# A change to a kernel

A Trainium2 kernel in raw Bass. Each change is traced through the code before it is run; then its result is given, and at the end why.

## The inputs

From the reference program:

~~~python
kernel_name = 'mk_conv_preact_d1_conv_nchw384_6276e6'
_drawn_inputs = setup_inputs
def setup_inputs(seed: int = 0):
    np.random.seed(seed)
    _w = jnp.asarray
    def _rec_inputs():
        import jax
        import jax.numpy as jnp
        _gk = jax.random.key(seed)
        x = -0.0001476 + 0.9999 * jax.random.normal(jax.random.fold_in(_gk, 1), (32, 384, 56, 56), jnp.float32)
        return x
    x = _rec_inputs()
    def _L0_conv_setup():
        import jax, jax.numpy as jnp
        import numpy as np
        C = 384
        def dwconv(x, w, pad_h, pad_w, stride=(1, 1)):
            return jax.lax.conv_general_dilated(x, w, window_strides=stride, padding=((pad_h, pad_h), (pad_w, pad_w)), dimension_numbers=('NCHW', 'OIHW', 'NCHW'), feature_group_count=C)
        key = jax.random.key(seed)
        ks = jax.random.split(key, 12)
        f = lambda k, shape: jax.random.normal(k, shape, dtype=jnp.float32) * 0.05
        return {'x': jax.random.normal(ks[0], (32, C, 56, 56), dtype=jnp.float32), 'w77': f(ks[1], (C, 1, 7, 7)), 'b77': f(ks[2], (C,)), 'w53': f(ks[3], (C, 1, 5, 3)), 'b53': f(ks[4], (C,)), 'w35': f(ks[5], (C, 1, 3, 5)), 'b35': f(ks[6], (C,)), 'w7w': f(ks[7], (C, 1, 1, 7)), 'w7h': f(ks[8], (C, 1, 7, 1)), 'w5w': f(ks[9], (C, 1, 1, 5)), 'w5h': f(ks[10], (C, 1, 5, 1))}
    _L0_conv_all = _L0_conv_setup()
    _L0_conv_in = {k: v for k, v in _L0_conv_all.items() if k in ('w77', 'b77', 'w53', 'b53', 'w35', 'b35', 'w7w', 'w7h', 'w5w', 'w5h', )}
    del _L0_conv_all
    return {
        "x": x,
        "L0_conv_w77": _L0_conv_in["w77"],
        "L0_conv_b77": _L0_conv_in["b77"],
        "L0_conv_w53": _L0_conv_in["w53"],
        "L0_conv_b53": _L0_conv_in["b53"],
        "L0_conv_w35": _L0_conv_in["w35"],
        "L0_conv_b35": _L0_conv_in["b35"],
        "L0_conv_w7w": _L0_conv_in["w7w"],
        "L0_conv_w7h": _L0_conv_in["w7h"],
        "L0_conv_w5w": _L0_conv_in["w5w"],
        "L0_conv_w5h": _L0_conv_in["w5h"],
    }
def setup_inputs(seed=0):
    import zlib
    import numpy as np
    out = dict(_drawn_inputs(seed))
    spreads = {}
    factors = {'L0_conv_w7w': 3.654, 'L0_conv_w7h': 3.761, 'L0_conv_w5w': 4.756, 'L0_conv_w5h': 4.898}
    for name, (base, spread) in spreads.items():
        noise = np.random.default_rng([zlib.crc32(name.encode()), seed]).standard_normal(out[name].shape)
        drawn = base * np.exp(spread * noise) if base else spread * noise
        out[name] = jnp.asarray(drawn.astype(out[name].dtype))
    for name, factor in factors.items():
        out[name] = (out[name] * factor).astype(out[name].dtype)
    return out
~~~

## The kernel

This version passes the check below.

~~~python
import concourse.bass as bass
from concourse import mybir
from contextlib import ExitStack
def kernel_body(nc: bass.Bass, x, w77, b77, w53, b53, w35, b35, w7w, w7h, w5w, w5h, out):
    fp32 = mybir.dt.float32
    fp16 = mybir.dt.float16
    ALU = mybir.AluOpType
    ACT = mybir.ActivationFunctionType
    AX = mybir.AxisListType
    B, C, H, W = x.shape
    P = 128
    GROUPS = 32
    CG = C // GROUPS
    Q = P // B
    ROWS = H // Q
    PIX = ROWS * W
    TW = 8
    NT = W // TW
    KP = ROWS * TW
    PAD = 3
    TAPS = 2 * PAD + 1
    OW = TW + 2 * PAD
    OR = ROWS + 2 * PAD
    BAND = OR * OW
    HALF = ROWS // 2
    BANK = 512
    TS = P + B
    CB = C // P
    CHUNK = 4
    NCH = CG // CHUNK
    LOAD_AT = (4, 5, 6, 7)
    XRING = 3
    STAT = 448
    NSTAT = CG * PIX // STAT
    STAT_SLOTS = 7
    PER_SLOT = NSTAT // STAT_SLOTS
    EPS = 1e-5
    XSCALE = 256.0
    KSCALE = 16384.0
    taps_strip = nc.dram_tensor("taps_strip", [C * 2 * BAND + BAND], fp16, kind="Internal").ap()
    chan_dram = nc.dram_tensor("chan_dram", [2, C], fp32, kind="Internal").ap()
    stats_dram = nc.dram_tensor("stats_dram", [P, 3], fp32, kind="Internal").ap()
    ctx = ExitStack()
    with ctx:
        def sb(name, shape, dt):
            return ctx.enter_context(nc.sbuf_tensor(name, shape, dt))
        def sem(name):
            return ctx.enter_context(nc.semaphore(name))
        xin = sb("xin", [P, XRING, CG, PIX], fp32)
        xnorm = sb("xnorm", [P, 3, PIX], fp32)
        xT = sb("xT", [KP, 2, 2, NT * TS + B], fp16)
        band = sb("band", [KP, CG, 2, BAND], fp16)
        y = sb("y", [P, 2, PIX], fp32)
        chan = sb("chan", [P, 2, C], fp32)
        norm = sb("norm", [P, 2, 2], fp32)
        bns = sb("bns", [P, NSTAT, 6], fp32)
        triple = sb("triple", [P, 3], fp32)
        quad = sb("quad", [P, Q, 3], fp32)
        mv = sb("mv", [P, 2], fp32)
        tmp = sb("tmp", [P, 4], fp32)
        root = sb("root", [P, 1], fp32)
        pace = sb("pace", [P, 1], fp32)
        ident = sb("ident", [P, P], fp32)
        k77 = sb("k77", [P, CB, TAPS, TAPS], fp32)
        k53 = sb("k53", [P, CB, 5, 3], fp32)
        k35 = sb("k35", [P, CB, 3, 5], fp32)
        k7w = sb("k7w", [P, CB, 7], fp32)
        k7h = sb("k7h", [P, CB, 7], fp32)
        k5w = sb("k5w", [P, CB, 5], fp32)
        k5h = sb("k5h", [P, CB, 5], fp32)
        tail = sb("tail", [1, BAND], fp16)
        bia = sb("bia", [P, 3, CB], fp32)
        outer7 = sb("outer7", [P, CB, 7, 7], fp32)
        outer5 = sb("outer5", [P, CB, 5, 5], fp32)
        kabs = sb("kabs", [P, CB, TAPS * TAPS], fp32)
        kmax = sb("kmax", [P, CB], fp32)
        krec = sb("krec", [P, CB], fp32)
        chcol = sb("chcol", [P, 2, CB], fp32)
        strip = sb("strip", [P, CB, 2, BAND], fp16)
        tps = ctx.enter_context(nc.psum_tensor("tps", [P, 2, 2 * BANK], fp32))
        cps = ctx.enter_context(nc.psum_tensor("cps", [P, 2, 2, BANK], fp32))
        weights_loaded = sem("weights_loaded")
        strip_zeroed = sem("strip_zeroed")
        ident_zeroed = sem("ident_zeroed")
        ident_ready = sem("ident_ready")
        setup_step = sem("setup_step")
        strip_ready = sem("strip_ready")
        chcol_ready = sem("chcol_ready")
        strip_saved = sem("strip_saved")
        chan_saved = sem("chan_saved")
        chan_loaded = sem("chan_loaded")
        x_loaded = [sem(f"x_loaded{q}") for q in range(Q)]
        x_stored = [sem(f"x_stored{k}") for k in range(NCH)]
        band_loaded = [sem(f"band_loaded{k}") for k in range(NCH)]
        triple_ready = sem("triple_ready")
        triple_saved = sem("triple_saved")
        quad_loaded = sem("quad_loaded")
        stat_step = sem("stat_step")
        var_ready = sem("var_ready")
        root_ready = sem("root_ready")
        norm_ready = sem("norm_ready")
        xnorm_ready = sem("xnorm_ready")
        transposed = sem("transposed")
        lo_ready = sem("lo_ready")
        conv_done = sem("conv_done")
        y_ready = sem("y_ready")
        sum_done = sem("sum_done")
        hi_ready = sem("hi_ready")
        N_STAT_STEPS = 8
        def x_block(dram, g, q, k, chunk):
            return bass.AP(dram.tensor, (g * CG + k) * H * W + q * PIX,
                           [[C * H * W, B], [H * W, chunk], [1, PIX]])
        def x_slot(g, q, k, chunk):
            return xin[q * B:(q + 1) * B, bass.ds(g % XRING, 1), k:k + chunk, :]
        block = ctx.enter_context(nc.Block())
        @block.sync
        def _(sp):
            small = [(k77[:, :, :, :], w77, 49), (k53[:, :, :, :], w53, 15), (k35[:, :, :, :], w35, 15),
                     (k7w[:, :, :], w7w, 7), (k7h[:, :, :], w7h, 7), (k5w[:, :, :], w5w, 5), (k5h[:, :, :], w5h, 5),
                     (bia[:, 0, :], b77, 1), (bia[:, 1, :], b53, 1), (bia[:, 2, :], b35, 1)]
            for dst, src, n in small:
                sp.dma_start(dst, bass.AP(src.tensor, 0, [[CB * n, P], [1, CB * n]])).then_inc(weights_loaded, 16)
            sp.wait_ge(strip_ready, 1)
            sp.wait_ge(strip_zeroed, 1)
            sp.dma_start(bass.AP(taps_strip.tensor, 0, [[CB * 2 * BAND, P], [1, CB * 2 * BAND]]),
                         strip[:, :, :, :]).then_inc(strip_saved, 16)
            sp.dma_start(bass.AP(taps_strip.tensor, C * 2 * BAND, [[BAND, 1], [1, BAND]]),
                         tail[:, :]).then_inc(strip_saved, 16)
            def load_band(g, k):
                n = CHUNK * 2 * BAND
                sp.dma_start(band[:, k * CHUNK:(k + 1) * CHUNK, :, :].rearrange("p c a n -> p (c a n)"),
                             bass.AP(taps_strip.tensor, (g * CG + k * CHUNK) * 2 * BAND,
                                     [[OW, ROWS], [1, TW], [1, n]])).then_inc(band_loaded[k], 16)
            def share_triples(g):
                sp.wait_ge(triple_ready, g + 1)
                sp.dma_start(bass.AP(stats_dram.tensor, 0, [[3, Q], [3 * Q, B], [1, 3]]),
                             triple[:, :]).then_inc(triple_saved, 16)
            def fetch_quads(g):
                sp.wait_ge(triple_saved, (g + 1) * 16)
                sp.dma_start(quad[:, :, :].rearrange("p q v -> p (q v)"),
                             bass.AP(stats_dram.tensor, 0, [[0, Q], [3 * Q, B], [1, 3 * Q]])).then_inc(quad_loaded, 16)
            def store(g, k):
                sp.wait_ge(sum_done, g * CG + (k + 1) * CHUNK + 2)
                for q in (0, 2, 1, 3):
                    sp.dma_start(x_block(out, g, q, k * CHUNK, CHUNK), x_slot(g, q, k * CHUNK, CHUNK)).then_inc(x_stored[k], 16)
            sp.wait_ge(strip_saved, 32)
            for k in range(NCH):
                load_band(0, k)
            share_triples(0)
            fetch_quads(0)
            def steps(g, first):
                for k in range(NCH):
                    if k == 1:
                        share_triples(g + 1)
                    sp.wait_ge(conv_done, g * CG + (k + 1) * CHUNK + 2)
                    sp.wait_ge(band_loaded[k], (g + 1) * 16)
                    load_band(g + 1, k)
                    if k == 1:
                        fetch_quads(g + 1)
                    if not first:
                        sp.wait_ge(x_stored[k], g * (16 * Q))
                    store(g, k)
            steps(0, True)
            with sp.Fori(1, GROUPS - 1) as g:
                steps(g, False)
            for k in range(NCH):
                sp.wait_ge(x_stored[k], (GROUPS - 1) * (16 * Q))
                store(GROUPS - 1, k)
            for k in range(NCH):
                sp.wait_ge(x_stored[k], GROUPS * (16 * Q))
        @block.gpsimd
        def _(pool):
            nc.gpsimd.memset(ident[:, :], 0.0).then_inc(ident_zeroed, 1)
            nc.gpsimd.memset(tail[:, :], 0.0)
            nc.gpsimd.memset(strip[:, :, :, :], 0.0).then_inc(strip_zeroed, 1)
            pool.wait_ge(ident_zeroed, 1)
            nc.gpsimd.affine_select(out=ident[:, :], in_=ident[:, :], compare_op=ALU.not_equal, fill=1.0,
                                    base=0, pattern=[[-1, P]], channel_multiplier=1).then_inc(ident_ready, 1)
            nc.gpsimd.memset(xT[:, :, :, :], 0.0).then_inc(conv_done, 2)
            pool.wait_ge(conv_done, 2)
            nc.gpsimd.memset(y[:, 0, 0:1], 0.0).then_inc(sum_done, 2)
            with pool.Fori(0, GROUPS) as g:
                for i in range(CG):
                    pool.wait_ge(y_ready, g * CG + i + 3)
                    xs = xin[:, bass.ds(g % XRING, 1), i, :].rearrange("p a n -> p (a n)")
                    nc.gpsimd.tensor_tensor(xs, xs, y[:, i % 2, :], ALU.add).then_inc(sum_done, 1)
        @block.scalar
        def _(act):
            def load(g, q, k, chunk):
                act.dma_start(x_slot(g, q, k, chunk), x_block(x, g, q, k, chunk)).then_inc(x_loaded[q], 16)
            def normalise(g, i, slot):
                xs = xin[:, bass.ds(g % XRING, 1), i, :].rearrange("p a (h t w) -> p (a h) t w", h=ROWS, w=TW)
                nrm = norm[:, bass.ds(g % 2, 1), :].rearrange("p a n -> p (a n)")
                tiles = xnorm[:, slot, ::-1].rearrange("p (t h w) -> p h t w", h=ROWS, w=TW)
                nc.scalar.activation(tiles, xs, ACT.Identity, bias=nrm[:, 1:2],
                                     scale=nrm[:, 0:1]).then_inc(xnorm_ready, 1)
            def high(slot):
                dst = xT[:, slot, 0, B:].rearrange("p (t c) -> p t c", c=TS)[:, :, 0:P]
                src = tps[0:KP, slot, 0:NT * P].rearrange("p (t c) -> p t c", c=P)
                nc.scalar.activation(dst, src, ACT.Copy).then_inc(hi_ready, 1)
            for k in range(0, CG, CHUNK):
                for q in (0, 2, 1, 3):
                    if k:
                        act.wait_ge(x_loaded[q], 16 * (k // CHUNK))
                    load(0, q, k, CHUNK)
            for q in (0, 2, 1, 3):
                act.wait_ge(x_loaded[q], 16 * NCH)
                load(1, q, 0, CG)
            act.wait_ge(chcol_ready, 1)
            act.dma_start(bass.AP(chan_dram.tensor, 0, [[CB, P], [C, 2], [1, CB]]), chcol[:, :, :]).then_inc(chan_saved, 16)
            def standard_deviation(g):
                act.wait_ge(var_ready, g + 1)
                nc.scalar.activation(root[:, :], tmp[:, 0:1], ACT.Sqrt).then_inc(root_ready, 1)
            act.wait_ge(chan_saved, 16)
            act.dma_start(chan[:, :, :], bass.AP(chan_dram.tensor, 0, [[0, P], [1, 2 * C]])).then_inc(chan_loaded, 16)
            standard_deviation(0)
            act.wait_ge(norm_ready, 1)
            act.wait_ge(transposed, 3)
            normalise(0, 0, 0)
            normalise(0, 1, 1)
            act.wait_ge(transposed, 4)
            act.wait_ge(conv_done, 2)
            high(0)
            act.wait_ge(chan_loaded, 16)
            def load_ahead(g, q, first):
                if not first and q == 0:
                    for k in range(NCH):
                        act.wait_ge(x_stored[k], g * (16 * Q))
                act.wait_ge(x_loaded[q], (g + 2) * 16 + (NCH - 1) * 16)
                load(g + 2, q, 0, CG)
            def steps(g, first, last):
                for i in range(CG):
                    n = g * CG + i
                    if i in LOAD_AT and not (type(g) is int and g + 2 >= GROUPS):
                        load_ahead(g, LOAD_AT.index(i), first)
                    if i + 1 < CG or not last:
                        act.wait_ge(transposed, n + 5)
                        act.wait_ge(conv_done, n + 2)
                        high((i + 1) % 2)
                    if i + 2 < CG or not last:
                        act.wait_ge(transposed, n + 3)
                        if i + 2 < CG:
                            normalise(g, i + 2, (i + 2) % 3)
                        else:
                            act.wait_ge(norm_ready, g + 2)
                            normalise(g + 1, i + 2 - CG, (i + 2) % 3)
                    act.wait_ge(conv_done, n + 3)
                    act.wait_ge(sum_done, n + 1)
                    nc.scalar.activation(y[:, i % 2, :].rearrange("p (a n) -> p a n", a=2),
                                         cps[:, i % 2, :, 0:HALF * W], ACT.Identity,
                                         bias=chan[:, 1, bass.ds(n, 1)],
                                         scale=chan[:, 0, bass.ds(n, 1)]).then_inc(y_ready, 1)
                    if not last and i == STAT_SLOTS + 2:
                        standard_deviation(g + 1)
            steps(0, True, False)
            with act.Fori(1, GROUPS - 2) as g:
                steps(g, False, False)
            steps(GROUPS - 2, False, False)
            steps(GROUPS - 1, False, True)
        @block.vector
        def _(dve):
            done = [0]
            def link(ins):
                done[0] += 1
                ins.then_inc(setup_step, 1)
                dve.wait_ge(setup_step, done[0])
            nc.vector.memset(tmp[:, 0:1], 0.0).then_inc(lo_ready, 2)
            nc.vector.memset(tmp[:, 1:2], 0.0).then_inc(y_ready, 2)
            nc.vector.memset(tmp[:, 2:3], 0.0).then_inc(transposed, 3)
            link(nc.vector.memset(triple[:, 0:1], 1.0))
            dve.wait_ge(weights_loaded, 160)
            nc.vector.tensor_tensor(outer7[:, :, :, :], k7h[:, :, :].unsqueeze(3).to_broadcast([P, CB, 7, 7]),
                                    k7w[:, :, :].unsqueeze(2).to_broadcast([P, CB, 7, 7]), ALU.mult)
            link(nc.vector.tensor_tensor(outer5[:, :, :, :], k5h[:, :, :].unsqueeze(3).to_broadcast([P, CB, 5, 5]),
                                         k5w[:, :, :].unsqueeze(2).to_broadcast([P, CB, 5, 5]), ALU.mult))
            link(nc.vector.tensor_tensor(k77[:, :, 1:6, 2:5], k77[:, :, 1:6, 2:5], k53[:, :, :, :], ALU.add))
            link(nc.vector.tensor_tensor(k77[:, :, 2:5, 1:6], k77[:, :, 2:5, 1:6], k35[:, :, :, :], ALU.add))
            link(nc.vector.tensor_tensor(k77[:, :, :, :], k77[:, :, :, :], outer7[:, :, :, :], ALU.add))
            link(nc.vector.tensor_tensor(k77[:, :, 1:6, 1:6], k77[:, :, 1:6, 1:6], outer5[:, :, :, :], ALU.add))
            flat = k77[:, :, :, :].rearrange("p c a b -> p c (a b)")
            link(nc.vector.scalar_tensor_tensor(out=kabs[:, :, :], in0=flat, scalar=-1.0, in1=flat, op0=ALU.mult, op1=ALU.max))
            link(nc.vector.tensor_reduce(kmax[:, :], kabs[:, :, :], AX.X, ALU.max))
            link(nc.vector.tensor_scalar(kmax[:, :], kmax[:, :], 1e-30, None, ALU.max))
            link(nc.vector.reciprocal(krec[:, :], kmax[:, :]))
            link(nc.vector.tensor_scalar(krec[:, :], krec[:, :], KSCALE, None, ALU.mult))
            link(nc.vector.tensor_tensor(kabs[:, :, :], flat, krec[:, :].unsqueeze(2).to_broadcast([P, CB, 49]), ALU.mult))
            dve.wait_ge(strip_zeroed, 1)
            hi, lo = [strip[:, :, part, :].rearrange("p c (a b) -> p c a b", b=OW)[:, :, OR - TAPS:, OW - TAPS:]
                      for part in range(2)]
            scaled = kabs[:, :, :].rearrange("p c (a b) -> p c a b", b=TAPS)
            link(nc.vector.tensor_copy(hi, scaled))
            nc.vector.tensor_tensor(lo, scaled, hi, ALU.subtract).then_inc(strip_ready, 1)
            nc.vector.tensor_scalar(chcol[:, 0, :], kmax[:, :], 1.0 / (KSCALE * XSCALE), None, ALU.mult)
            link(nc.vector.tensor_tensor(bia[:, 0, :], bia[:, 0, :], bia[:, 1, :], ALU.add))
            nc.vector.tensor_tensor(chcol[:, 1, :], bia[:, 0, :], bia[:, 2, :], ALU.add).then_inc(chcol_ready, 1)
            def statistics(g, s):
                if type(g) is int and g == 0:
                    if s * STAT % (CHUNK * PIX) == 0:
                        for q in range(Q):
                            dve.wait_ge(x_loaded[q], 16 * (s * STAT // (CHUNK * PIX) + 1))
                elif s == 0:
                    for q in range(Q):
                        dve.wait_ge(x_loaded[q], (g + NCH) * 16)
                xg = xin[:, bass.ds(g % XRING, 1), :, :].rearrange("p a c n -> p (a c n)")
                return nc.vector.bn_stats(bns[:, s, :], xg[:, s * STAT:(s + 1) * STAT])
            def aggregate(g):
                dve.wait_ge(stat_step, N_STAT_STEPS * g + 1)
                nc.vector.memset(pace[:, :], 0.0)
                nc.vector.bn_aggr(triple[:, 1:3], bns[:, :, :].rearrange("p s v -> p (s v)")).then_inc(triple_ready, 1)
            ve, r0, u = tmp[:, 0:1], tmp[:, 1:2], tmp[:, 2:3]
            def variance(g):
                dve.wait_ge(quad_loaded, (g + 1) * 16)
                nc.vector.memset(pace[:, :], 0.0)
                nc.vector.bn_aggr(mv[:, :], quad[:, :, :].rearrange("p q v -> p (q v)")).then_inc(stat_step, 1)
                dve.wait_ge(stat_step, N_STAT_STEPS * g + 2)
                nc.vector.tensor_scalar(ve, mv[:, 1:2], EPS, None, ALU.add).then_inc(var_ready, 1)
            def finish_norm(g):
                step = N_STAT_STEPS * g + 2
                nrm = norm[:, bass.ds(g % 2, 1), :].rearrange("p a n -> p (a n)")
                dve.wait_ge(root_ready, g + 1)
                nc.vector.reciprocal(r0, root[:, :]).then_inc(stat_step, 1)
                dve.wait_ge(stat_step, step + 1)
                nc.vector.tensor_tensor(u, r0, r0, ALU.mult).then_inc(stat_step, 1)
                dve.wait_ge(stat_step, step + 2)
                nc.vector.tensor_tensor(u, u, ve, ALU.mult).then_inc(stat_step, 1)
                dve.wait_ge(stat_step, step + 3)
                nc.vector.tensor_scalar(u, u, -0.5 * XSCALE, 1.5 * XSCALE, ALU.mult, ALU.add).then_inc(stat_step, 1)
                dve.wait_ge(stat_step, step + 4)
                nc.vector.tensor_tensor(nrm[:, 0:1], r0, u, ALU.mult).then_inc(stat_step, 1)
                dve.wait_ge(stat_step, step + 5)
                nc.vector.tensor_tensor(u, mv[:, 0:1], nrm[:, 0:1], ALU.mult).then_inc(stat_step, 1)
                dve.wait_ge(stat_step, step + 6)
                nc.vector.tensor_scalar(nrm[:, 1:2], u, -1.0, None, ALU.mult).then_inc(norm_ready, 1)
            def low(n, slot):
                dve.wait_ge(hi_ready, n + 1)
                hi = xT[:, slot, 0, B:].rearrange("p (t c) -> p t c", c=TS)[:, :, 0:P]
                lo = xT[:, slot, 1, B:].rearrange("p (t c) -> p t c", c=TS)[:, :, 0:P]
                src = tps[0:KP, slot, 0:NT * P].rearrange("p (t c) -> p t c", c=P)
                nc.vector.tensor_tensor(lo, src, hi, ALU.subtract).then_inc(lo_ready, 1)
            for s in range(NSTAT):
                last = statistics(0, s)
            last.then_inc(stat_step, 1)
            aggregate(0)
            variance(0)
            finish_norm(0)
            low(0, 0)
            def steps(g, last_group):
                for i in range(CG):
                    if not last_group and i == STAT_SLOTS + 3:
                        finish_norm(g + 1)
                    if i + 1 < CG or not last_group:
                        low(g * CG + i + 1, (i + 1) % 2)
                    if not last_group:
                        if i < STAT_SLOTS:
                            if i == 0:
                                dve.wait_ge(triple_ready, g + 1)
                            for s in range(i * PER_SLOT, (i + 1) * PER_SLOT):
                                last = statistics(g + 1, s)
                            if i == STAT_SLOTS - 1:
                                last.then_inc(stat_step, 1)
                                dve.wait_ge(triple_saved, (g + 1) * 16)
                                aggregate(g + 1)
                        if i == STAT_SLOTS + 2:
                            variance(g + 1)
            with dve.Fori(0, GROUPS - 1) as g:
                steps(g, False)
            steps(GROUPS - 1, True)
        @block.tensor
        def _(pe):
            def transpose(n, xslot, slot):
                pe.wait_ge(xnorm_ready, n + 1)
                pe.wait_ge(lo_ready, n + 1)
                for t in range(NT):
                    last = nc.tensor.transpose(tps[0:KP, slot, t * P:(t + 1) * P],
                                               xnorm[:, xslot, t * KP:(t + 1) * KP], ident[:, :])
                last.then_inc(transposed, 1)
            def convolve(n, i):
                slot = i % 2
                pe.wait_ge(lo_ready, n + 3)
                pe.wait_ge(y_ready, n + 1)
                mats = [band[:, i, part, :].rearrange("p (h w) -> p h w", w=OW) for part in range(2)]
                todo = []
                for t in range(NT):
                    w0 = W - (t + 1) * TW
                    lo = max(w0 - PAD, 0)
                    n_w = min(w0 + TW + PAD, W) - lo
                    off = lo - (w0 - PAD)
                    pieces = [(0, HALF, PAD, B), (HALF, HALF, PAD + HALF, B),
                              (0, PAD, PAD + ROWS, 0), (ROWS - PAD, PAD, 0, 2 * B)]
                    for xpart, kparts in ((0, (0, 1)), (1, (0,))):
                        for ho, rows, mrow, shift in pieces:
                            half, r = divmod(ho, HALF)
                            dst = cps[:, slot, half, 0:HALF * W].rearrange("p (h w) -> p h w", w=W)[:, r:r + rows, lo:lo + n_w]
                            for kpart in kparts:
                                todo.append((half, dst, xT[:, slot, xpart, t * TS + shift:t * TS + shift + P],
                                             mats[kpart][:, mrow:mrow + rows, off:off + n_w]))
                first = [next(j for j, m in enumerate(todo) if m[0] == half) for half in range(2)]
                final = [max(j for j, m in enumerate(todo) if m[0] == half) for half in range(2)]
                for j, (half, dst, stationary, moving) in enumerate(todo):
                    last = nc.tensor.matmul(dst, stationary, moving, start=j in first, stop=j in final,
                                            skip_group_check=True)
                last.then_inc(conv_done, 1)
            pe.wait_ge(ident_ready, 1)
            pe.wait_ge(transposed, 3)
            transpose(0, 0, 0)
            def steps(g, last_group):
                for i in range(CG):
                    n = g * CG + i
                    if i + 1 < CG or not last_group:
                        transpose(n + 1, (i + 1) % 3, (i + 1) % 2)
                    if i % CHUNK == 0:
                        pe.wait_ge(band_loaded[i // CHUNK], (g + 1) * 16)
                    convolve(n, i)
            with pe.Fori(0, GROUPS - 1) as g:
                steps(g, False)
            steps(GROUPS - 1, True)
_INS = ['x', 'L0_conv_w77', 'L0_conv_b77', 'L0_conv_w53', 'L0_conv_b53', 'L0_conv_w35', 'L0_conv_b35',
        'L0_conv_w7w', 'L0_conv_w7h', 'L0_conv_w5w', 'L0_conv_w5h']
def kernel(**inputs):
    import numpy as _np
    import concourse.bacc as _bacc
    from concourse import mybir as _mybir
    from concourse.bass_utils import run_bass_kernel_spmd as _run
    nc = _bacc.Bacc("TRN2", target_bir_lowering=False, num_devices=1)
    arrays, args = {}, []
    for name in _INS:
        a = _np.asarray(inputs[name])
        if a.ndim == 4 and name != 'x':
            a = a[:, :, ::-1, ::-1]
        a = _np.ascontiguousarray(a)
        arrays[f"in_{name}_dram"] = a
        args.append(nc.dram_tensor(f"in_{name}_dram", a.shape, _mybir.dt.from_np(a.dtype), kind="ExternalInput").ap())
    shape = arrays["in_x_dram"].shape
    args.append(nc.dram_tensor("out_0_dram", shape, _mybir.dt.float32, kind="ExternalOutput").ap())
    kernel_body(nc, *args)
    r = _run(nc, [arrays], core_ids=[0])
    return r.results[0]["out_0_dram"]
~~~

## The check

Each version is built for the chip and then run in the instruction-level simulator with its race detector on. The run must end, and the outputs must be finite and agree with the reference within bounds. A version can fail by a data race, a semaphore race, a deadlock, NaN or inf, wrong values, a read of memory that it has not written, or a refusal by the build. The simulator fills memory that was never written with NaN and refuses most reads of bytes that still belong to an earlier tile.

## Change 1, to the kernel above

~~~diff
--- before.py
+++ after.py
@@ -16,24 +16,30 @@
     PIX = ROWS * W
     TW = 8
     NT = W // TW
-    KP = ROWS * TW
+    HR = ROWS // 2
+    GAP = P - HR * TW
     PAD = 3
     TAPS = 2 * PAD + 1
     OW = TW + 2 * PAD
     OR = ROWS + 2 * PAD
     BAND = OR * OW
-    HALF = ROWS // 2
+    HALF = W // 2
     BANK = 512
-    TS = P + B
+    SEG = 4 * TW
+    HALO_AT = {(False, 0): (0, 0), (False, 1): (0, SEG), (True, 0): (P - SEG, P - SEG), (True, 1): (P - SEG, P - 2 * SEG)}
     CB = C // P
     CHUNK = 4
     NCH = CG // CHUNK
-    LOAD_AT = (4, 5, 6, 7)
-    XRING = 3
+    LOAD_AT = (5, 6, 7, 8)
+    XRING = 4
     STAT = 448
     NSTAT = CG * PIX // STAT
-    STAT_SLOTS = 7
-    PER_SLOT = NSTAT // STAT_SLOTS
+    PER_STEP = 2
+    EARLY = 7
+    N_EARLY = (CG - EARLY) * PER_STEP
+    LATE = (NSTAT - N_EARLY) // PER_STEP
+    VAR_AT = LATE + 3
+    MATS_AT = {8: (1, 0), 0: (0, 1), 4: (0, 2)}
     EPS = 1e-5
     XSCALE = 256.0
     KSCALE = 16384.0
@@ -47,9 +53,11 @@
         def sem(name):
             return ctx.enter_context(nc.semaphore(name))
         xin = sb("xin", [P, XRING, CG, PIX], fp32)
-        xnorm = sb("xnorm", [P, 3, PIX], fp32)
-        xT = sb("xT", [KP, 2, 2, NT * TS + B], fp16)
-        band = sb("band", [KP, CG, 2, BAND], fp16)
+        xnorm = sb("xnorm", [P, 3, NT * P], fp32)
+        xT = sb("xT", [P, 2, 2, NT * P], fp16)
+        halo = sb("halo", [P, 2, NT * P], fp16)
+        band = sb("band", [P, CG, 2, BAND], fp16)
+        edge = sb("edge", [P, CG, 2, 2, PAD * OW], fp16)
         y = sb("y", [P, 2, PIX], fp32)
         chan = sb("chan", [P, 2, C], fp32)
         norm = sb("norm", [P, 2, 2], fp32)
@@ -60,6 +68,7 @@
         tmp = sb("tmp", [P, 4], fp32)
         root = sb("root", [P, 1], fp32)
         pace = sb("pace", [P, 1], fp32)
+        ones = sb("ones", [P, NT], fp16)
         ident = sb("ident", [P, P], fp32)
         k77 = sb("k77", [P, CB, TAPS, TAPS], fp32)
         k53 = sb("k53", [P, CB, 5, 3], fp32)
@@ -106,12 +115,24 @@
         y_ready = sem("y_ready")
         sum_done = sem("sum_done")
         hi_ready = sem("hi_ready")
+        halo_zeroed = sem("halo_zeroed")
+        edge_zeroed = sem("edge_zeroed")
+        band_zeroed = sem("band_zeroed")
+        xnorm_zeroed = sem("xnorm_zeroed")
+        halo_below = sem("halo_below")
+        halo_rest = sem("halo_rest")
+        edge_ready = sem("edge_ready")
         N_STAT_STEPS = 8
         def x_block(dram, g, q, k, chunk):
             return bass.AP(dram.tensor, (g * CG + k) * H * W + q * PIX,
                            [[C * H * W, B], [H * W, chunk], [1, PIX]])
         def x_slot(g, q, k, chunk):
             return xin[q * B:(q + 1) * B, bass.ds(g % XRING, 1), k:k + chunk, :]
+        def halo_copy(slot, part, below):
+            src_p, dst_p = HALO_AT[below, part]
+            dst = halo[dst_p:dst_p + SEG, slot, :].rearrange("p (t c) -> p t c", c=P)
+            src = xT[src_p:src_p + SEG, slot, part, :].rearrange("p (t c) -> p t c", c=P)
+            return (dst[:, :, 0:P - B], src[:, :, B:P]) if below else (dst[:, :, B:P], src[:, :, 0:P - B])
         block = ctx.enter_context(nc.Block())
         @block.sync
         def _(sp):
@@ -128,9 +149,12 @@
                          tail[:, :]).then_inc(strip_saved, 16)
             def load_band(g, k):
                 n = CHUNK * 2 * BAND
-                sp.dma_start(band[:, k * CHUNK:(k + 1) * CHUNK, :, :].rearrange("p c a n -> p (c a n)"),
-                             bass.AP(taps_strip.tensor, (g * CG + k * CHUNK) * 2 * BAND,
-                                     [[OW, ROWS], [1, TW], [1, n]])).then_inc(band_loaded[k], 16)
+                dst = band[:, k * CHUNK:(k + 1) * CHUNK, :, :].rearrange("p c a n -> p (c a n)")
+                base = (g * CG + k * CHUNK) * 2 * BAND
+                for p0, h0, rows in ((0, 0, HR), (GAP, HR, HR)):
+                    sp.dma_start(dst[p0:p0 + rows * TW, :],
+                                 bass.AP(taps_strip.tensor, base + h0 * OW,
+                                         [[OW, rows], [1, TW], [1, n]])).then_inc(band_loaded[k], 16)
             def share_triples(g):
                 sp.wait_ge(triple_ready, g + 1)
                 sp.dma_start(bass.AP(stats_dram.tensor, 0, [[3, Q], [3 * Q, B], [1, 3]]),
@@ -144,22 +168,22 @@
                 for q in (0, 2, 1, 3):
                     sp.dma_start(x_block(out, g, q, k * CHUNK, CHUNK), x_slot(g, q, k * CHUNK, CHUNK)).then_inc(x_stored[k], 16)
             sp.wait_ge(strip_saved, 32)
+            sp.wait_ge(band_zeroed, 1)
             for k in range(NCH):
                 load_band(0, k)
             share_triples(0)
             fetch_quads(0)
             def steps(g, first):
                 for k in range(NCH):
-                    if k == 1:
-                        share_triples(g + 1)
                     sp.wait_ge(conv_done, g * CG + (k + 1) * CHUNK + 2)
-                    sp.wait_ge(band_loaded[k], (g + 1) * 16)
+                    sp.wait_ge(band_loaded[k], (g + 1) * 32)
                     load_band(g + 1, k)
-                    if k == 1:
-                        fetch_quads(g + 1)
                     if not first:
                         sp.wait_ge(x_stored[k], g * (16 * Q))
                     store(g, k)
+                    if k == 0:
+                        share_triples(g + 1)
+                        fetch_quads(g + 1)
             steps(0, True)
             with sp.Fori(1, GROUPS - 1) as g:
                 steps(g, False)
@@ -176,28 +200,44 @@
             pool.wait_ge(ident_zeroed, 1)
             nc.gpsimd.affine_select(out=ident[:, :], in_=ident[:, :], compare_op=ALU.not_equal, fill=1.0,
                                     base=0, pattern=[[-1, P]], channel_multiplier=1).then_inc(ident_ready, 1)
-            nc.gpsimd.memset(xT[:, :, :, :], 0.0).then_inc(conv_done, 2)
-            pool.wait_ge(conv_done, 2)
+            nc.gpsimd.memset(band[:, :, :, :], 0.0).then_inc(band_zeroed, 1)
+            nc.gpsimd.memset(xnorm[:, :, :], 0.0).then_inc(xnorm_zeroed, 1)
+            nc.gpsimd.memset(ones[:, :], 1.0)
+            nc.gpsimd.memset(halo[:, :, :], 0.0).then_inc(halo_zeroed, 1)
+            nc.gpsimd.memset(edge[:, :, :, :, :], 0.0).then_inc(edge_zeroed, 1)
+            nc.gpsimd.memset(y[:, 1, 0:1], 0.0).then_inc(conv_done, 2)
+            pool.wait_ge(halo_zeroed, 1)
             nc.gpsimd.memset(y[:, 0, 0:1], 0.0).then_inc(sum_done, 2)
-            with pool.Fori(0, GROUPS) as g:
+            def below(n, slot):
+                pool.wait_ge(hi_ready, n + 1)
+                dst, src = halo_copy(slot, 0, True)
+                one = ones[P - SEG:P, :].unsqueeze(2).to_broadcast([SEG, NT, P - B])
+                nc.gpsimd.tensor_tensor(dst, src, one, ALU.mult).then_inc(halo_below, 1)
+            def steps(g, last):
                 for i in range(CG):
-                    pool.wait_ge(y_ready, g * CG + i + 3)
+                    n = g * CG + i
+                    if i + 1 < CG or not last:
+                        below(n + 1, (i + 1) % 2)
+                    pool.wait_ge(y_ready, n + 3)
                     xs = xin[:, bass.ds(g % XRING, 1), i, :].rearrange("p a n -> p (a n)")
                     nc.gpsimd.tensor_tensor(xs, xs, y[:, i % 2, :], ALU.add).then_inc(sum_done, 1)
+            below(0, 0)
+            with pool.Fori(0, GROUPS - 1) as g:
+                steps(g, False)
+            steps(GROUPS - 1, True)
         @block.scalar
         def _(act):
             def load(g, q, k, chunk):
                 act.dma_start(x_slot(g, q, k, chunk), x_block(x, g, q, k, chunk)).then_inc(x_loaded[q], 16)
             def normalise(g, i, slot):
-                xs = xin[:, bass.ds(g % XRING, 1), i, :].rearrange("p a (h t w) -> p (a h) t w", h=ROWS, w=TW)
+                xs = xin[:, bass.ds(g % XRING, 1), i, :].rearrange("p a (h t w) -> p (a t) h w", h=ROWS, w=TW)
                 nrm = norm[:, bass.ds(g % 2, 1), :].rearrange("p a n -> p (a n)")
-                tiles = xnorm[:, slot, ::-1].rearrange("p (t h w) -> p h t w", h=ROWS, w=TW)
+                tiles = xnorm[:, slot, ::-1]
+                tiles = bass.AP(tiles.tensor, tiles.offset, [tiles.ap[0], [-P, NT], [-GAP, 2], [-1, HR * TW]])
                 nc.scalar.activation(tiles, xs, ACT.Identity, bias=nrm[:, 1:2],
                                      scale=nrm[:, 0:1]).then_inc(xnorm_ready, 1)
             def high(slot):
-                dst = xT[:, slot, 0, B:].rearrange("p (t c) -> p t c", c=TS)[:, :, 0:P]
-                src = tps[0:KP, slot, 0:NT * P].rearrange("p (t c) -> p t c", c=P)
-                nc.scalar.activation(dst, src, ACT.Copy).then_inc(hi_ready, 1)
+                nc.scalar.activation(xT[:, slot, 0, :], tps[:, slot, 0:NT * P], ACT.Copy).then_inc(hi_ready, 1)
             for k in range(0, CG, CHUNK):
                 for q in (0, 2, 1, 3):
                     if k:
@@ -215,6 +255,7 @@
             act.dma_start(chan[:, :, :], bass.AP(chan_dram.tensor, 0, [[0, P], [1, 2 * C]])).then_inc(chan_loaded, 16)
             standard_deviation(0)
             act.wait_ge(norm_ready, 1)
+            act.wait_ge(xnorm_zeroed, 1)
             act.wait_ge(transposed, 3)
             normalise(0, 0, 0)
             normalise(0, 1, 1)
@@ -222,17 +263,22 @@
             act.wait_ge(conv_done, 2)
             high(0)
             act.wait_ge(chan_loaded, 16)
-            def load_ahead(g, q, first):
-                if not first and q == 0:
-                    for k in range(NCH):
-                        act.wait_ge(x_stored[k], g * (16 * Q))
-                act.wait_ge(x_loaded[q], (g + 2) * 16 + (NCH - 1) * 16)
-                load(g + 2, q, 0, CG)
-            def steps(g, first, last):
+            def load_ahead(g, q):
+                act.wait_ge(x_loaded[q], (g - 1 + NCH) * 16)
+                load(g, q, 0, CG)
+            def steps(g, last):
                 for i in range(CG):
                     n = g * CG + i
-                    if i in LOAD_AT and not (type(g) is int and g + 2 >= GROUPS):
-                        load_ahead(g, LOAD_AT.index(i), first)
+                    if type(g) is int and g == 0:
+                        if i < Q:
+                            load_ahead(2, i)
+                        elif i >= CG - Q:
+                            load_ahead(3, i - (CG - Q))
+                    elif i in LOAD_AT and not (type(g) is int and g + 3 >= GROUPS):
+                        if i == LOAD_AT[0]:
+                            for k in range(NCH):
+                                act.wait_ge(x_stored[k], g * (16 * Q))
+                        load_ahead(g + 3, LOAD_AT.index(i))
                     if i + 1 < CG or not last:
                         act.wait_ge(transposed, n + 5)
                         act.wait_ge(conv_done, n + 2)
@@ -246,17 +292,17 @@
                             normalise(g + 1, i + 2 - CG, (i + 2) % 3)
                     act.wait_ge(conv_done, n + 3)
                     act.wait_ge(sum_done, n + 1)
-                    nc.scalar.activation(y[:, i % 2, :].rearrange("p (a n) -> p a n", a=2),
-                                         cps[:, i % 2, :, 0:HALF * W], ACT.Identity,
-                                         bias=chan[:, 1, bass.ds(n, 1)],
+                    nc.scalar.activation(y[:, i % 2, :].rearrange("p (h a w) -> p a h w", h=ROWS, w=HALF),
+                                         cps[:, i % 2, :, 0:ROWS * HALF].rearrange("p a (h w) -> p a h w", w=HALF),
+                                         ACT.Identity, bias=chan[:, 1, bass.ds(n, 1)],
                                          scale=chan[:, 0, bass.ds(n, 1)]).then_inc(y_ready, 1)
-                    if not last and i == STAT_SLOTS + 2:
+                    if not last and i == VAR_AT:
                         standard_deviation(g + 1)
-            steps(0, True, False)
-            with act.Fori(1, GROUPS - 2) as g:
-                steps(g, False, False)
-            steps(GROUPS - 2, False, False)
-            steps(GROUPS - 1, False, True)
+            steps(0, False)
+            with act.Fori(1, GROUPS - 3) as g:
+                steps(g, False)
+            for g in range(GROUPS - 3, GROUPS):
+                steps(g, g == GROUPS - 1)
         @block.vector
         def _(dve):
             done = [0]
@@ -333,72 +379,113 @@
                 nc.vector.tensor_scalar(nrm[:, 1:2], u, -1.0, None, ALU.mult).then_inc(norm_ready, 1)
             def low(n, slot):
                 dve.wait_ge(hi_ready, n + 1)
-                hi = xT[:, slot, 0, B:].rearrange("p (t c) -> p t c", c=TS)[:, :, 0:P]
-                lo = xT[:, slot, 1, B:].rearrange("p (t c) -> p t c", c=TS)[:, :, 0:P]
-                src = tps[0:KP, slot, 0:NT * P].rearrange("p (t c) -> p t c", c=P)
-                nc.vector.tensor_tensor(lo, src, hi, ALU.subtract).then_inc(lo_ready, 1)
+                nc.vector.tensor_tensor(xT[:, slot, 1, :], tps[:, slot, 0:NT * P], xT[:, slot, 0, :],
+                                        ALU.subtract).then_inc(lo_ready, 1)
+            def halo_parts(n, slot):
+                dst, src = halo_copy(slot, 0, False)
+                nc.vector.tensor_copy(dst, src)
+                dve.wait_ge(lo_ready, n + 3)
+                dst, src = halo_copy(slot, 1, False)
+                nc.vector.tensor_copy(dst, src)
+                dst, src = halo_copy(slot, 1, True)
+                nc.vector.tensor_copy(dst, src).then_inc(halo_rest, 1)
+            def edge_matrices(g, k):
+                dve.wait_ge(band_loaded[k], (g + 1) * 32)
+                if not (type(g) is int and g == 0):
+                    dve.wait_ge(conv_done, (g - 1) * CG + (k + 1) * CHUNK + 2)
+                ch = slice(k * CHUNK, (k + 1) * CHUNK)
+                top = (PAD + ROWS) * OW
+                for below, m0 in ((False, top), (True, 0)):
+                    src_p, lo_p = HALO_AT[below, 1]
+                    m = band[src_p:src_p + SEG, ch, :, m0:m0 + PAD * OW]
+                    nc.vector.tensor_copy(edge[src_p:src_p + SEG, ch, :, int(below), :], m)
+                    ins = nc.vector.tensor_copy(edge[lo_p:lo_p + SEG, ch, 0, int(below), :], m[:, :, 0, :])
+                ins.then_inc(edge_ready, 1)
             for s in range(NSTAT):
                 last = statistics(0, s)
             last.then_inc(stat_step, 1)
             aggregate(0)
             variance(0)
             finish_norm(0)
+            dve.wait_ge(edge_zeroed, 1)
+            edge_matrices(0, 0)
             low(0, 0)
-            def steps(g, last_group):
+            dve.wait_ge(halo_zeroed, 1)
+            halo_parts(0, 0)
+            def steps(g):
+                first = type(g) is int and g == 0
+                more = [not (type(g) is int and g + ahead >= GROUPS) for ahead in range(3)]
                 for i in range(CG):
-                    if not last_group and i == STAT_SLOTS + 3:
+                    if i == VAR_AT + 1 and more[1]:
                         finish_norm(g + 1)
-                    if i + 1 < CG or not last_group:
+                    if i + 1 < CG or more[1]:
                         low(g * CG + i + 1, (i + 1) % 2)
-                    if not last_group:
-                        if i < STAT_SLOTS:
-                            if i == 0:
-                                dve.wait_ge(triple_ready, g + 1)
-                            for s in range(i * PER_SLOT, (i + 1) * PER_SLOT):
-                                last = statistics(g + 1, s)
-                            if i == STAT_SLOTS - 1:
-                                last.then_inc(stat_step, 1)
-                                dve.wait_ge(triple_saved, (g + 1) * 16)
-                                aggregate(g + 1)
-                        if i == STAT_SLOTS + 2:
-                            variance(g + 1)
-            with dve.Fori(0, GROUPS - 1) as g:
-                steps(g, False)
-            steps(GROUPS - 1, True)
+                        halo_parts(g * CG + i + 1, (i + 1) % 2)
+                    if i in MATS_AT and more[MATS_AT[i][0]]:
+                        edge_matrices(g + MATS_AT[i][0], MATS_AT[i][1])
+                    if i == VAR_AT and more[1]:
+                        variance(g + 1)
+                    if i <= LATE and more[1]:
+                        n = NSTAT // LATE if first else PER_STEP
+                        start = i * n + (0 if first else N_EARLY)
+                        for s in range(start, min(start + n, NSTAT)):
+                            last = statistics(g + 1, s)
+                        if i == LATE:
+                            last.then_inc(stat_step, 1)
+                            dve.wait_ge(triple_saved, (g + 1) * 16)
+                            aggregate(g + 1)
+                    if i >= EARLY and more[2]:
+                        if i == EARLY:
+                            dve.wait_ge(triple_ready, g + 2)
+                        for s in range((i - EARLY) * PER_STEP, (i - EARLY + 1) * PER_STEP):
+                            statistics(g + 2, s)
+            steps(0)
+            with dve.Fori(1, GROUPS - 2) as g:
+                steps(g)
+            steps(GROUPS - 2)
+            steps(GROUPS - 1)
         @block.tensor
         def _(pe):
             def transpose(n, xslot, slot):
                 pe.wait_ge(xnorm_ready, n + 1)
                 pe.wait_ge(lo_ready, n + 1)
                 for t in range(NT):
-                    last = nc.tensor.transpose(tps[0:KP, slot, t * P:(t + 1) * P],
-                                               xnorm[:, xslot, t * KP:(t + 1) * KP], ident[:, :])
+                    last = nc.tensor.transpose(tps[:, slot, t * P:(t + 1) * P],
+                                               xnorm[:, xslot, t * P:(t + 1) * P], ident[:, :])
                 last.then_inc(transposed, 1)
+            spans = []
+            for t in range(NT):
+                reach = W - (t + 1) * TW - PAD
+                for half in range(2):
+                    lo, hi = max(reach, half * HALF), min(reach + OW, (half + 1) * HALF)
+                    if lo < hi:
+                        spans.append((t, half, lo - half * HALF, hi - lo, lo - reach))
             def convolve(n, i):
                 slot = i % 2
-                pe.wait_ge(lo_ready, n + 3)
+                pe.wait_ge(hi_ready, n + 1)
                 pe.wait_ge(y_ready, n + 1)
-                mats = [band[:, i, part, :].rearrange("p (h w) -> p h w", w=OW) for part in range(2)]
-                todo = []
-                for t in range(NT):
-                    w0 = W - (t + 1) * TW
-                    lo = max(w0 - PAD, 0)
-                    n_w = min(w0 + TW + PAD, W) - lo
-                    off = lo - (w0 - PAD)
-                    pieces = [(0, HALF, PAD, B), (HALF, HALF, PAD + HALF, B),
-                              (0, PAD, PAD + ROWS, 0), (ROWS - PAD, PAD, 0, 2 * B)]
-                    for xpart, kparts in ((0, (0, 1)), (1, (0,))):
-                        for ho, rows, mrow, shift in pieces:
-                            half, r = divmod(ho, HALF)
-                            dst = cps[:, slot, half, 0:HALF * W].rearrange("p (h w) -> p h w", w=W)[:, r:r + rows, lo:lo + n_w]
-                            for kpart in kparts:
-                                todo.append((half, dst, xT[:, slot, xpart, t * TS + shift:t * TS + shift + P],
-                                             mats[kpart][:, mrow:mrow + rows, off:off + n_w]))
-                first = [next(j for j, m in enumerate(todo) if m[0] == half) for half in range(2)]
-                final = [max(j for j, m in enumerate(todo) if m[0] == half) for half in range(2)]
-                for j, (half, dst, stationary, moving) in enumerate(todo):
-                    last = nc.tensor.matmul(dst, stationary, moving, start=j in first, stop=j in final,
-                                            skip_group_check=True)
+                started = set()
+                for xpart, kpart in ((0, 0), (0, 1), (1, 0)):
+                    if xpart == 1:
+                        pe.wait_ge(lo_ready, n + 3)
+                    mat = band[:, i, kpart, :].rearrange("p (h w) -> p h w", w=OW)[:, PAD:PAD + ROWS, :]
+                    for t, half, col, cols, off in spans:
+                        dst = cps[:, slot, half, 0:ROWS * HALF].rearrange("p (h w) -> p h w", w=HALF)
+                        nc.tensor.matmul(dst[:, :, col:col + cols], xT[:, slot, xpart, t * P:(t + 1) * P],
+                                         mat[:, :, off:off + cols], start=half not in started, stop=False,
+                                         skip_group_check=True)
+                        started.add(half)
+                pe.wait_ge(halo_below, n + 1)
+                pe.wait_ge(halo_rest, n + 1)
+                for kpart in range(2):
+                    mat = edge[:, i, kpart, :, :].rearrange("p e (h w) -> p e h w", w=OW)
+                    for j, (t, half, col, cols, off) in enumerate(spans):
+                        dst = cps[:, slot, half, col:col + cols]
+                        dst = bass.AP(dst.tensor, dst.offset,
+                                      [dst.ap[0], [(ROWS - PAD) * HALF, 2], [HALF, PAD], [1, cols]])
+                        stop = kpart == 1 and not any(s[1] == half for s in spans[j + 1:])
+                        last = nc.tensor.matmul(dst, halo[:, slot, t * P:(t + 1) * P], mat[:, :, :, off:off + cols],
+                                                start=False, stop=stop, skip_group_check=True)
                 last.then_inc(conv_done, 1)
             pe.wait_ge(ident_ready, 1)
             pe.wait_ge(transposed, 3)
@@ -409,7 +496,8 @@
                     if i + 1 < CG or not last_group:
                         transpose(n + 1, (i + 1) % 3, (i + 1) % 2)
                     if i % CHUNK == 0:
-                        pe.wait_ge(band_loaded[i // CHUNK], (g + 1) * 16)
+                        pe.wait_ge(band_loaded[i // CHUNK], (g + 1) * 32)
+                        pe.wait_ge(edge_ready, g * NCH + i // CHUNK + 1)
                     convolve(n, i)
             with pe.Fori(0, GROUPS - 1) as g:
                 steps(g, False)
~~~

### Trace

1. Hunks in order.
- Constants: `HR`=7, `GAP`=72, `HALF`=28, `SEG`=32, `XRING`=4, `LOAD_AT`=(5..8), `NSTAT`=21, `N_EARLY`=10, `LATE`=5, `VAR_AT`=8, `MATS_AT`.
- Buffers: `xnorm`, `xT`, `band` reshaped to 128 partitions; new `halo`, `edge`, `ones`.
- Seven new semaphores; `halo_copy`.
- SP: `load_band` issues two DMAs, waits become `*32`; `share_triples`/`fetch_quads` move to after `store` at k==0.
- Pool: new memsets, the `xT` memset removed, `below`.
- ACT: new `normalise` pattern, `high`, `load_ahead`, `y` layout.
- DVE: `low`, `halo_parts`, `edge_matrices`, new statistics schedule.
- PE: full transposes, `spans`, halo matmuls, `edge_ready`.

2. Space per partition, in bytes. `xin` 4·12·784·4=150528; `xnorm` 10752; `xT` 7168; `halo` 3584; `band` 12·2·280·2=13440; `edge` 12·2·2·42·2=4032; `y` 6272; `chan` 3072; `strip` 3360; `tail` 560; `ident` 512; `bns` 504; `k77`, `outer7`, `kabs` 1764; `outer5` 300; `k53`, `k35` 360; the 1-D kernels 288; the rest about 210. The total is about 206700. The Trainium skill (SBUF — State Buffer) gives about 208 KiB usable, 212992 bytes. It fits with about 6 KiB left.

3. Statistics schedule. `LATE` = (21−10)//2 = 5. For g=0: n=21//5=4, i=0..5 start at 0, 4, …, 20; i=5 does s=20 only, so all 21 are covered. For g≥1: starts 10, 12, …, 20, with s=0..9 done at i=7..11 of the previous group. `last.then_inc(stat_step, 1)` fires once per group at i=5, so there are still 8 steps per group. `variance` runs at i=8 and `finish_norm` at i=9, ahead of ACT's `norm_ready` wait at i=10. The early `bn_stats` overwrite `bns` behind `dve.wait_ge(triple_ready, g + 2)`, which is the `bn_aggr` of g+1. The counts agree.

4. Deadlock through SP? At k==0 SP waits for `conv_done` ≥ 12g+6 (n=12g+3 done), loads the band, stores, then waits for `triple_ready` ≥ g+2. DVE gives that at i=5, after `low(12g+6)`. That needs `high` at ACT i=5, which for g≥1 first waits `x_stored[k]` ≥ 64g. Those stores of group g−1 were issued before SP entered steps(g). `triple_saved` ≥ (g+1)·16 was also issued earlier. `variance` at i=8 needs `fetch_quads(g+1)`, issued immediately after. `edge_matrices(g+1,0)` at i=8 needs the band loaded at k=0. `edge_matrices(g,2)` at i=4 needs band (g,2), issued at the end of steps(g−1). No cycle forms.

5. `x_loaded`. Group 0 brings it to 48 and group 1 to 64. `load_ahead(2)` waits (1+3)·16=64 and ends at 80; `load_ahead(3)` waits 80. `statistics(2,0)` waits (2+3)·16=80, at DVE i=7 of g=0. Could load 3 be in flight and confuse that wait? Load 3 is issued only after ACT has itself seen 80, so 80 always means load 2 has landed. ACT i=8 also waits `sum_done`-ordered work. For g≥1, `load_ahead(g+3)` at i=5..8 waits (g+5)·16, the value DVE waits for in `statistics(g+2,0)` at i=7. The increments are chained by that wait. Ring slot (g+3)%4 held group g−1, whose stores are awaited at `i == LOAD_AT[0]`. The last load is at g=28, for group 31.

6. `band`. The memset is ordered by `band_zeroed`. The rows go to partitions 0–55 and 72–127; 56–71 stay zero. `xnorm` from offset 895 uses steps −128, −72, −1 and writes 127..72 and 55..0 in each tile. The gap is zeroed behind `xnorm_zeroed`. The lowest address is 895−768−72−55=0, inside the tensor.

7. Operand shapes in `normalise`. The input is `p (a t) h w` = [7,14,8], and the output is [7,2,56]. Both have 784 elements, and both stream as t, h, w. Input row h=0 lands at tile position 127, consistent with the reversal in the old code. Band row for partitions ≥72 is `HR`+…, so position 127 is reversed row 13 in both layouts. Whether the builder accepts differing dims is not shown; the passing code's `y` activation and DMAs do not settle it.

8. Band write-after-read against the new DVE reader. `edge_matrices(g,k)` reads `band` chunk k. `load_band(g+1,k)` waits `conv_done` ≥ 12g+4k+6. That convolve followed PE's wait `edge_ready` ≥ 3g+k+1. `edge_ready` order: (0,0)=1, then i=0 (0,1)=2, i=4 (0,2)=3, i=8 (1,0)=4, which matches. The increment sits on the last of four copies on the in-order DVE queue. The `edge` overwrite waits for the previous group's `conv_done` for that chunk. This is closed.

9. `edge` contents. Above: partitions 0–31 hold both kparts, 32–63 hold kpart 0. Below: 96–127 hold both, 64–95 hold kpart 0. `halo` matches: hi 0–31, lo 32–63, lo 64–95, hi 96–127. Reversed rows 0–2 are original rows 13–11, taken from q−1 through the column shift B. With `top` = 17·`OW`, band[h][m] is strip row h+m; taps occupy rows 13..19. For h=0..2, m=17..19 gives rows 17..22, where 20+ runs into the next strip's leading zeros. h=3 gives rows 20–22, zero. Below: partitions 96–103 are h=10, m=0..2, rows 10–12, zero; h=11..13 reach the taps. The destination rows 0–2 and 11–13 match the old `pieces`. The unwritten halo columns stay zero from the memset.

10. `halo_parts`, first copy. It reads `xT` part 0, written by ACT; `low` waited `hi_ready` ≥ n+1 just before on the same queue. The lo copies wait `lo_ready` ≥ n+3. Write-after-read on `halo` slot against convolve(n−2): `high` for n waited `conv_done` ≥ (n−1)+2 = n+1, meaning convolves 0..n−2 done. Pool's `below` inherits the same through `hi_ready`. The three DVE copies write disjoint partitions.

11. `xT` overwrite by `high(n)` against halo reads of n−2: convolve(n−2) waited `halo_below` and `halo_rest` ≥ n−1 before its last matmuls, so the `conv_done` wait covers them. `tps` rewrite waits `lo_ready` n+1, unchanged.

12. `ones`. `nc.gpsimd.memset(ones[:, :], 1.0)` carries no increment; `below` reads it on Pool. The next instruction, the `halo` memset, increments `halo_zeroed`, and `pool.wait_ge(halo_zeroed, 1)` precedes `below`. The Trainium skill (GPSIMD Engine Reference) says an instruction completes when all eight cores finish, and each core starts N+1 after its share of N; so that completion covers `ones`. Both inputs start at partition 96. `edge_zeroed` and `halo_zeroed` are awaited on DVE.

13. PSUM. Each half is a bank with 392 columns. `start` is set only on the first matmul per half, clearing the bank's bits; later ones overwrite or add. Spans: reach 45, 37, 29, 21, 13, 5, −3 cover columns 0–55. The halo destination steps 308, 28, 1 end at row 13. `y` reads `p a h w` to the correct columns. `pe.wait_ge(y_ready, n + 1)` is kept. On `tps`, ACT's `high` precedes DVE's `low` through `hi_ready`.

14. Weighing. No fault was found in counts, order or indices. The riskiest new accesses are the Pool read of `ones`, closed by `pool.wait_ge(halo_zeroed, 1)`, and the cross-quadrant copies into `halo`, closed through `conv_done`. A build refusal of the mismatched operand dims remains possible but unshown. The forecast is a pass.

Verdict before the run: it passes the check (chance of passing: 62 in 100).

### Result

The version failed with a data race.

~~~text
RaceCondition: Serialization hazard (Pool instruction with Q7 core 6 writing SBUF partitions 96-111 then Pool instruction with Q7 core 0 writing SBUF partitions 96-111): the earlier instruction is Pool instruction #16 and engine Pool is only synchronized with Pool instructions through #15 when the current instruction issues; two Q7 cores both reading, or both writing, the same 16 SBUF partitions at the same time can corrupt data and hang the Pool engine (seen on trn2 hardware). Make the Pool engine wait for the earlier instruction's completion before it issues the current one.
Earlier instruction:
I-373 :  PL Memset out=[dt.float32@y_set:[[1568, 128], [1, 1]]] mode=Const constant=0  update:S[sum_done]+=2
Current instruction:
I-375 :  PL TensorTensor wait:S[hi_ready]>=1 out=[dt.float16@halo_set+172032:[[1792, 32], [128, 7], [1, 96]]] in=[dt.float16@xT_set+344096:[[3584, 32], [128, 7], [1, 96]], dt.float16@ones_set+672:[[7, 32], [1, 7], [0, 96]]] op=AluOpType.mult  update:S[halo_below]++1
~~~

## Trying a fix

Pool #16, `nc.gpsimd.memset(y[:, 0, 0:1], 0.0)`, starts at partition 0, so core 6 writes partitions 96-111. The first `below` TensorTensor starts at partition 96, so core 0 writes those partitions. Its waits cover Pool only through #15: nothing waits for `sum_done` 2. Change 1 set this off by putting `below` on Pool with slices from `P - SEG`. The loop repeats the slip both ways: `below(n + 1)` follows add n-1, and add n follows `below(n + 1)`, while the add uses cores 6 and 7 on partitions 96-127. A repair by waits must wait for completion at every switch: `sum_done` 2 before `below(0, 0)`, `sum_done` n+2 before `below(n + 1)`, and `halo_below` n+2 after it. Waits keep the copy on Pool, as intended.

~~~diff
--- before.py
+++ after.py
@@ -218,8 +218,11 @@
                     n = g * CG + i
                     if i + 1 < CG or not last:
+                        pool.wait_ge(sum_done, n + 2)
                         below(n + 1, (i + 1) % 2)
+                        pool.wait_ge(halo_below, n + 2)
                     pool.wait_ge(y_ready, n + 3)
                     xs = xin[:, bass.ds(g % XRING, 1), i, :].rearrange("p a n -> p (a n)")
                     nc.gpsimd.tensor_tensor(xs, xs, y[:, i % 2, :], ALU.add).then_inc(sum_done, 1)
+            pool.wait_ge(sum_done, 2)
             below(0, 0)
             with pool.Fori(0, GROUPS - 1) as g:
~~~

Before `below(n + 1)`, the memset and adds 0..n-1 give `sum_done` exactly n+2. After it, `halo_below` reaches n+2. Both are Pool's own earlier increments, so the waits form no cycle. The last add needs no new wait, because `below(383)` completed before add 382. No buffer or semaphore is added. The remaining risk is a second fault in the new statistics, edge or operand layouts, which the early stop may have hidden. Chance of passing: 79 in 100.

The patched version passed the check.

The run confirms that the waits clear the reported race and that no later fault stops the check; the patched version was not run on a chip. The patch cures the fault. Pool stays on the same work, giving up only the overlap between cores of neighbouring `below` and add instructions. The loop waits and the one before `below(0, 0)` were tested only together. Every other printed Pool operand starts at partition 0.

## Why change 1 failed

The rule comes from the message: two Q7 cores must not both write, or both read, the same 16 partitions at once, whichever tensors are involved. The cores are counted from the start partition of the operand. Before the change every Pool operand started at partition 0, so each group of partitions kept one core, and neighbouring instructions needed no wait for this.

The message says that corruption and a Pool hang can follow, seen on trn2 hardware; whether this version would suffer them on a chip is not shown.

The trace in hindsight. Step 12 stopped short; what it says of `ones` holds. It wrote "Both inputs start at partition 96" after the same-byte order on `ones`, without asking which cores serve an operand that starts there.

No step visited the Pool neighbour of `below(0, 0)`: the `sum_done` memset, issued after `pool.wait_ge(halo_zeroed, 1)`. The code shows that ACT first waits on `sum_done` inside `steps`, after `high(0)`, so `hi_ready` cannot cover it. In the loop the existing waits fell short as well: `hi_ready` n+2 does not cover add n-1, and `y_ready` n+3 covers `below(n)` but not `below(n + 1)`. The patched version supplies both. Step 14's "No fault was found in counts, order or indices" missed this missing order, and it named the wrong risk.

Step 9 has a slip: h=0..2 with m=17..19 gives rows 17..21, not 17..22; its conclusion stands. Step 1 has another: `xnorm` already had 128 partitions, and only its free size changed. Step 14's open risk, a refusal of the mismatched operand dims, did not come about: the patched version passed with `normalise` unchanged.

To carry over. When a change adds a GpSimd compute instruction or moves one of its operands, count the Q7 cores from each operand's start partition. If an earlier GpSimd instruction that may still be running reads, or writes, the same 16 partitions through another core, and the new one does the same, even in another tensor, GpSimd must wait for the earlier one's completion before it issues the new one. Otherwise give both the same start partition, or move the work to another engine. Two instructions that serve those partitions through the same core need no wait for this.
